# A change to a kernel

A Trainium2 kernel in raw Bass. Each change is traced through the code before it is run; then its result is given, and at the end why.

## The inputs

From the reference program:

~~~python
kernel_name = 'mk_sandwich_d2_jaxref_r8_ec12b3'
~~~

The reference program's inputs, by name, type and shape:

~~~text
L0_attn_x: float32 [4, 512, 256]
L0_attn_rms_w: float32 [256]
L0_attn_wq: float32 [256, 256]
L0_attn_bq: float32 [256]
L0_attn_wk: float32 [256, 256]
L0_attn_bk: float32 [256]
L0_attn_wv: float32 [256, 256]
L0_attn_bv: float32 [256]
L0_attn_wo: float32 [256, 256]
L0_attn_bo: float32 [256]
L0_ffn_Wg: float32 [256, 8]
L0_ffn_w1: float32 [8, 256, 1024]
L0_ffn_w2: float32 [8, 1024, 256]
L1_attn_W_qkv: float32 [768, 256]
L1_attn_W_proj: float32 [256, 256]
L1_ffn_gate_w: float32 [8, 256]
L1_ffn_w_gate: float32 [8, 128, 256]
L1_ffn_w_up: float32 [8, 128, 256]
L1_ffn_w_down: float32 [8, 256, 128]
L1_ffn_sh_gate: float32 [256, 256]
L1_ffn_sh_up: float32 [256, 256]
L1_ffn_sh_down: float32 [256, 256]
L1_ffn_se_gate_w: float32 [1, 256]
~~~

## The kernel

This version passes the check below. Parts that the changes do not touch are left out, as marked.

~~~python
from contextlib import ExitStack
import numpy as np
import concourse.bass as bass
from concourse import mybir
F32 = mybir.dt.float32
BF16 = mybir.dt.bfloat16
F32R = mybir.dt.float32r
I32 = mybir.dt.int32
U32 = mybir.dt.uint32
ALU = mybir.AluOpType
ACT = mybir.ActivationFunctionType
AX_X = mybir.AxisListType.X
P = 128
BATCH, SEQ, D = 4, 512, 256
HEADS, HD = 16, 16
# ... lines 16 to 20 left out
GROUPS = 4
HPG = HEADS // GROUPS
STEPS = BATCH * GROUPS
# ... lines 24 to 29 left out
CT = CAP // P
# ... lines 31 to 33 left out
def held(eng, gate, on, value):
    eng.wait_ge(on, value)
    eng.sem_inc(gate, 1)
class Joining:
    def __init__(self, nc, ctx, keep, tag, then_stats=True):
        self.nc, self.keep, self.then_stats = nc, keep, then_stats
        sb = lambda n, shape: ctx.enter_context(nc.sbuf_tensor(f"{tag}_{n}", shape, F32))
        sem = lambda n: ctx.enter_context(nc.semaphore(f"{tag}_{n}"))
# ... lines 42 to 48 left out
    def stats_of(self, src, n0, i):
        ins = self.nc.vector.bn_stats(self.stats[:, i, :],
                                      src[:, bass.ds(n0 + i, 1), :].rearrange("p a d -> p (a d)"))
# ... lines 52 to 109 left out
STACKS = 3
# ... lines 111 to 113 left out
def stack_buffers(sb, rope):
    q_tiles = HPG * (32 if rope else 64) // P
    return {"q_st": [sb(f"q_st{i}", [P, q_tiles, SEQ], F32R) for i in range(STACKS)],
            "k_st": [sb(f"k_st{i}", [P, HPG, SEQ], F32R) for i in range(STACKS)],
            "v": sb("v", [P, 2, TPB, HEADS, VW]), "nm": sb("nm", [P, q_tiles, TPB, P], F32R)}
def need(eng, sem, count):
    if count > 0:
        eng.wait_ge(sem, count)
def max_work(k):
# ... lines 123 to 128 left out
    return [(h, 0, h * P) for h in range(HPG)]
# ... lines 130 to 141 left out
def misc_plan(rope, q_tiles):
    start, done = {}, {}
    def put(name, T, s, done_T, done_s):
        start[name], done[name] = (T, s), (done_T, done_s)
# ... lines 146 to 155 left out
    for b in range(1, BATCH):
        T = (b - 1) * GROUPS
# ... lines 158 to 170 left out
    for b in range(BATCH - 1):
        T = (b + 1) * GROUPS
# ... lines 173 to 196 left out
    for name in sorted(start, key=lambda name: start[name]):
        T, at = start[name]
# ... lines 199 to 203 left out
        done_at.setdefault(done[name], []).append(name)
    return {name: (n % M_BANKS, n // M_BANKS) for n, name in enumerate(order)}, first, final, fills_at, done_at
def attention_phase(nc, keep, w, layer, route, w1=None, w2=None, early=None, stacks=None, wide=None):
    wide = wide or []
    rope = layer == 0
    scale = 2 * float(HD) ** -0.5 if rope else float(D) ** -0.5
    DIMS = HD // 2 if rope else HD
    SLOT = 32 if rope else 64
    Q_TILES = HPG * SLOT // P
    PER_TILE = HPG // Q_TILES
    ROWS = slice(2, 2 + 3 * DIMS)
    TILE_HEADS = P // DIMS
    PT = 2 * HEADS // TILE_HEADS
# ... lines 217 to 219 left out
    SHARED = TILE_HEADS // HPG
    FILL, FIRST, FINAL, FILLS_AT, DONE_AT = misc_plan(rope, Q_TILES)
    held_sems = []
    with ExitStack() as ctx:
        def sb(name, shape, dt=F32):
            return ctx.enter_context(nc.sbuf_tensor(f"a{layer}_{name}", shape, dt))
        def psum(name, shape, dt=F32):
            return ctx.enter_context(nc.psum_tensor(f"a{layer}_{name}", shape, dt))
        def sem(name):
            held_sems.append(nc.alloc_semaphore(name=f"a{layer}_{name}"))
            return held_sems[-1]
        if not rope:
            w_qk = sb("w_qk", [P, KC, 4, P])
            w_v, w_o = sb("w_v", [P, KC, D]), sb("w_o", [P, KC, D])
        identr = sb("identr", [P, P], F32R)
        if rope:
            w_qk, w_v, w_o, w_g, rms_w = early["qk"], early["v"], early["o"], early["g"], early["rms_w"]
            bias, bias_v, bias_o, rot = early["bias"], early["bias_v"], early["bias_o"], (early["rot1"], early["rot2"])
            part = [sb("part_q", [P, 2, SEQ]), sb("part_k", [P, 2, SEQ])]
            resid = sb("resid", [P, TPB, D])
        y_t = sb("y_t", [P, KC, SEQ])
        hi, lo = [[sb(f"{n}{i}", [P, SEQ], F32R) for i in range(2)] for n in ("hi", "lo")]
        stacks = stacks or stack_buffers(sb, rope)
        q_st, k_st, v, nm = stacks["q_st"], stacks["k_st"], stacks["v"], stacks["nm"]
        q_less = sb("q_less", [P, Q_TILES, SEQ], F32R)
        probs = sb("probs", [P, PROBS, SEQ])
        nmax = sb("nmax", [P, 2, TPB, HPG])
        pv_sb = sb("pv_sb", [P, SEQ])
        mask_f, masked_s = sb("mask_f", [P, SEQ]), [sb(f"masked_s{i}", [P, SEQ]) for i in range(2)]
        rsum = sb("rsum", [P, TPB, HPG])
        o_t = sb("o_t", [P, KC, SEQ])
        stats, moments = sb("stats", [P, TPB, 6]), sb("moments", [P, 2, TPB, 2])
        var_eps, inv = sb("var_eps", [P, 2, TPB]), sb("inv", [P, TPB])
        ps_a = [psum(f"ps_a{i}", [P, SEQ]) for i in range(A_BANKS)]
        ps_b = [psum(f"ps_b{i}", [P, SEQ]) for i in range(B_BANKS)]
        ps_pv = psum("ps_pv", [P, SEQ])
        ps_m = [psum(f"ps_m{i}", [P, SEQ]) for i in range(M_BANKS)]
        weights_in, cleared_rows, ones_in = sem("weights_in"), sem("cleared_rows"), sem("ones_in")
        mask_wide = sem("mask_wide")
        v_zeroed, v_ready, identr_ready = sem("v_zeroed"), sem("v_ready"), sem("identr_ready")
        y_first, y_ready = sem("y_first"), sem("y_ready")
# ... lines 261 to 267 stand in the diff
        centred, resid_ready = sem("centred"), sem("resid_ready")
        sub_stats, x_stats, sub_moments, x_moments = sem("sub_stats"), sem("x_stats"), sem("sub_moments"), sem("x_moments")
        sub_var, x_var, sub_root, x_root = sem("sub_var"), sem("x_var"), sem("sub_root"), sem("x_root")
        normed, joined = sem("normed"), sem("joined")
        wide_in, wide_hi, wide_lo = sem("wide_in"), sem("wide_hi"), sem("wide_lo")
        q_zeroed = sem("q_zeroed")
        gates, get_at = route["gates"], route["get_at"]
        if rope:
            n_stats, n_moments = sb("n_stats", [P, TILES, 6]), sb("n_moments", [P, TILES, 2])
            n_var, n_sq = sb("n_var", [P, TILES]), sb("n_sq", [P, TILES])
            ry_t = sb("ry_t", [P, KC, SEQ])
            logits, ex_in, expd = sb("logits", [P, TILES, E0]), sb("ex_in", [P, TILES, E0 + 2]), sb("expd", [P, TILES, E0 + 2])
            top, top_at, top_atf = sb("top", [P, TILES, 8]), sb("top_at", [P, TILES, 8], U32), sb("top_atf", [P, TILES, 2])
            total, inv_total = sb("total", [P, TILES]), sb("inv_total", [P, TILES])
            numbers = sb("numbers", [P, E0])
            hot, hot_sum = sb("hot", [P, 2, TILES, E0]), sb("hot_sum", [P, TILES, E0], BF16)
            prior = sb("prior", [P, TILES + 1, E0], BF16)
            before, ones = sb("before", [P, P], BF16), sb("ones", [P, P], BF16)
            picked, rank, fits = sb("picked", [P, 2, TILES, E0]), sb("rank", [P, 2, TILES]), sb("fits", [P, 2, TILES])
            slot, far, put_at = sb("slot", [P, 2, TILES]), sb("far", [P, 2, TILES]), sb("put_at", [P, 2, TILES], U32)
            n_chain, n_var_ready, n_root = sem("n_chain"), sem("n_var_ready"), sem("n_root")
            first_in, first_hi, first_lo, second_in = sem("first_in"), sem("first_hi"), sem("first_lo"), sem("second_in")
            route_consts, ry_ready, chain = sem("route_consts"), sem("ry_ready"), sem("chain")
            to_exp, exp_done, hot_ready = sem("to_exp"), sem("exp_done"), sem("hot_ready")
            slots_ready, scattered = sem("slots_ready"), sem("scattered")
        else:
            rows2 = [sb(f"rows2_{i}", [P, 2, D]) for i in range(DEEP)]
            c_stats, c_moments = sb("c_stats", [P, TPB, 6]), sb("c_moments", [P, 2, TPB, 2])
            c_var, c_inv = sb("c_var", [P, 2, TPB]), sb("c_inv", [P, TPB])
            gathered = [sem(f"gathered{i}") for i in range(DEEP)]
            scaled_done, summed, c_normed, c_joined = sem("scaled_done"), sem("summed"), sem("c_normed"), sem("c_joined")
            c_stats_done, c_moments_done, c_var_ready, c_root = [
                [sem(f"{n}{i}") for i in range(2)] for n in ("c_stats_done", "c_moments_done", "c_var_ready", "c_root")]
        SHARE = wide[0][1].shape[-1] // BATCH if wide else 1
        wide_raw = [sb(f"wide_raw{n}", [P, KC, SHARE]) for n in range(len(wide))]
        scratch = w["scratch"]
        def wide_cols(a, b):
            return a[:, :, b * SHARE:(b + 1) * SHARE]
        def bank(name):
            return ps_m[FILL[name][0]]
        def filled(eng, name):
            eng.wait_ge(m_full[FILL[name][0]], FILL[name][1] + 1)
        def emptied(eng, name):
# ... lines 311 to 316 stand in the diff
            return a.rearrange("p i h -> p (i h)")
        block = ctx.enter_context(nc.Block())
        @block.sync
        def _(sp):
            if not rope:
                for dst, src in ((w_qk[:, :, :, :], w["qk"]), (w_v[:, :, :], w["v"]), (w_o[:, :, :], w["o"])):
                    sp.dma_start(dst, src).then_inc(weights_in, 16)
            def store_pieces(b, at):
                j = ORDER[at]
                sp.wait_ge(pieces, b * PT + (at + 1))
                rows = slice(0, 2) if j < PT // 2 else slice(0, 3, 2)
                rest = 2 if j < PT // 2 else 1
                sp.dma_start(scratch[b % 2, j, rows].rearrange("r p s -> p r s"),
                             hi[at % 2][:, :].bitcast(F32).unsqueeze(1).to_broadcast([P, 2, SEQ]))\
                  .then_inc(pieces_out[at % 2], 16)
                sp.dma_start(scratch[b % 2, j, rest], lo[at % 2][:, :].bitcast(F32)).then_inc(pieces_out[at % 2], 16)
            def load_stacks(t):
                b, g = divmod(t, GROUPS)
                if g % SHARED == 0:
                    for i in range(2):
                        sp.wait_ge(pieces_out[i], 16 * b * PT + 32 * (g // SHARED + 1))
                if t >= STACKS:
                    sp.wait_ge(b_full, (t - STACKS + 1) * PROBS)
                elif not rope:
# ... lines 341 to 354 stand in the diff
                    slots = w["dispatched"][e * CAP:(e + 1) * CAP, :].rearrange("(p t) d -> p t d", t=CT)
                    a, n = at * CLEAR, min(CLEAR, CT - at * CLEAR)
                    sp.dma_start(slots[:, a:a + n, :], sub[:, TILES - CLEAR:TILES - CLEAR + n, :])\
# ... lines 358 to 364 stand in the diff
                load_stacks(t)
            for T in range(STEPS):
                b, g = divmod(T, GROUPS)
                if wide and g == 0:
                    if b > 0:
                        sp.wait_ge(wide_lo, b * len(wide))
                    for n, (src, _, _) in enumerate(wide):
                        sp.dma_start(wide_raw[n][:, :, :], wide_cols(src, b)).then_inc(wide_in, 16)
                if STACKS <= T + 1 < STEPS:
                    load_stacks(T + 1)
                if rope and T < 6:
                    clear_slots(3 * T, 3 * T + 3)
                if rope and T == 11:
                    sp.dma_start(w1["raw"][:, :, :], w["w1"][0].rearrange("(c p) f -> p c f", p=P)).then_inc(first_in, 16)
                if rope and T == 12:
                    sp.dma_start(w2["raw"][:, :, :], w["w2"][0].rearrange("(c p) d -> p c d", p=P)).then_inc(second_in, 16)
                if g in (1, 2) and b + 1 < BATCH:
                    for at in range(PT):
                        if (at == PT - 1) == (g == 2):
                            store_pieces(b + 1, at)
            if rope:
                sp.wait_ge(second_in, 16)
        @block.gpsimd
        def _(pool):
            def normalise(b, i):
                n = b * TPB + i
                if i == 0 and rope:
                    pool.wait_ge(n_chain, 5)
                elif i == 0:
                    pool.wait_ge(c_root[1], b + 1)
                if b == BATCH - 1 and i == 0 and rope:
                    pool.wait_ge(keep["cleared"], 16 * (E0 + 1) * -(-CT // CLEAR))
                nc.gpsimd.tensor_scalar(tile(sub, n), tile(x, n), mean[:, n:n + 1],
                                        (rin if rope else rstd)[:, n:n + 1], ALU.subtract, ALU.mult).then_inc(y_ready, 1)
            def causal(t, n):
                pool.wait_ge(exps, t * PROBS + (4, 8, 8, 10)[n])
                blocks = (probs[:, 0:4, 0:P], probs[:, 4:8, 0:P], probs[:, 4:8, 3 * P:SEQ],
                          probs[:, 8:10, :].rearrange("p k (h n) -> p (k h) n", h=2)[:, :, 0:P])[n]
                nc.gpsimd.affine_select(out=blocks, in_=blocks, compare_op=ALU.is_ge, fill=0.0, base=0,
                                        pattern=[[0, HPG], [1, P]], channel_multiplier=-1).then_inc(masked, 1)
# ... lines 405 to 437 left out
            def route_tables():
                nc.gpsimd.iota(numbers[:, :], [[1, E0]], base=0, channel_multiplier=0,
# ... lines 440 to 444 left out
                nc.gpsimd.affine_select(out=before[:, :], in_=before[:, :], compare_op=ALU.is_gt, fill=0.0, base=0,
# ... lines 446 to 488 left out
            for T in range(STEPS + 2):
                b, g = divmod(T, GROUPS)
                for s in range(MAXES):
# ... lines 492 to 502 left out
                    if rope and (T, s) in ((9, 1), (13, 0), (16, 8)):
                        root(1, (T - 8) // GROUPS)
# ... lines 505 to 518 left out
                        nc.gpsimd.tensor_tensor(w1["lo"][:, :, :], w1["raw"][:, :, :], w1["hi"][:, :, :].bitcast(F32),
                                                ALU.subtract).then_inc(first_lo, 1)
                    if rope and T == 14 and s in (3, 5, 7, 9):
                        scatter((s - 3) // 2)
                    if rope and T == 17 and s in (3, 5, 7, 9):
                        scatter(TPB + (s - 3) // 2)
                    if rope and b + 1 < BATCH:
                        if g == 1 and s == 6:
                            turn(b + 1, 0)
                        if g == 1 and s == 10:
                            lower(b + 1, 0)
                        if g == 2 and s == 3:
                            turn(b + 1, 1)
                        if g == 2 and s == 5:
                            lower(b + 1, 1)
                    if rope and 0 <= b - 1 and T < STEPS:
                        if g == 1 and s in (3, 4):
                            residual(b - 1, s - 3)
                        if g == 2 and s in (8, 9):
                            residual(b - 1, s - 6)
                    if wide and g == 2 and s in (4, 6) and b < BATCH:
                        n = s // 2 - 2
                        pool.wait_ge(wide_hi, b * len(wide) + n + 1)
                        nc.gpsimd.tensor_tensor(wide_cols(wide[n][2], b), wide_raw[n][:, :, :],
                                                wide_cols(wide[n][1], b).bitcast(F32), ALU.subtract).then_inc(wide_lo, 1)
            if rope:
                root(0, BATCH - 1)
                root(1, BATCH - 1)
                for n in range(2 * TPB, TILES):
                    scatter(n)
                pool.wait_ge(scattered, 16 * 2 * TILES)
        @block.scalar
        def _(act):
            def y_evac(b, c):
                name = ("yt", b, c)
                filled(act, name)
                if rope:
# ... lines 556 to 561 stand in the diff
                act.wait_ge(turned, b * 2 + which + 1)
                buffer_free(b, which)
                nc.scalar.copy(hi[which][:, :], part[which][:, 0, :]).then_inc(hi_done, 1)
            def upper_evac(b, j):
                name, at = ("pr", b, j), ORDER.index(j)
                filled(act, name)
                buffer_free(b, at)
                nc.scalar.copy(hi[at % 2][:, :], bank(name)[:, :]).then_inc(hi_done, 1)
            def v_evac(b, i):
                name = ("v", b, i)
                filled(act, name)
                if not rope and b < 2 and i == 0:
                    act.wait_ge(v_ready, 1)
                nc.scalar.copy(v[:, b % 2, 2 * i:2 * i + 2, :, 0:HD],
                               bank(name)[:, :].rearrange("p (i h d) -> p i h d", i=2, d=HD)).then_inc(free(name), 1)
            def less_evac(t, n):
                name = ("nm", t, n)
                filled(act, name)
                nc.scalar.copy(q_less[:, n, :], bank(name)[:, :]).then_inc(free(name), 1)
            def o_evac(b, c):
                name = ("ot", b, c)
                filled(act, name)
                if rope:
                    nc.scalar.activation(o_t[:, c, :], bank(name)[:, :], ACT.Identity,
                                         bias=bias_v[:, c:c + 1]).then_inc(free(name), 1)
                else:
                    nc.scalar.copy(o_t[:, c, :], bank(name)[:, :]).then_inc(free(name), 1)
            def out_evac(b, half):
                name = ("out", b, half)
                filled(act, name)
                n = b * TPB + 2 * half
                nc.scalar.copy(sub[:, n:n + 2, :], bank(name)[:, :].rearrange("p (i d) -> p i d", i=2))\
                    .then_inc(free(name), 1)
            def route_evac(b, c):
                name = ("rt", b, c)
                filled(act, name)
                if b > 0:
# ... lines 599 to 618 left out
            def level(which, like):
                shape = list(like.shape)
                source = keep["level"][:, which:which + 1]
                for _ in shape[2:]:
                    source = source.unsqueeze(1)
                return source.to_broadcast(shape)
            def clear_stack(i):
                nc.scalar.copy(k_st[i][:, :, :], level(0, k_st[i][:, :, :])).then_inc(cleared_rows, 1)
                nc.scalar.copy(q_st[i][:, :, :], level(0, q_st[i][:, :, :])).then_inc(q_zeroed, 1)
                act.wait_ge(cleared_rows, i + 1)
                for h in range(HPG):
                    base = h % PER_TILE * SLOT
                    rows = k_st[i][base:base + SLOT, h, :]
                    nc.scalar.copy(rows, keep["level"][base:base + SLOT, 1:2].to_broadcast([SLOT, SEQ])).then_inc(ones_in, 1)
            if not rope:
                clear_stack(0)
                nc.scalar.copy(nm[:, :, :, :], level(0, nm[:, :, :, :])).then_inc(v_zeroed, 1)
                for b in range(2):
                    for i in range(TPB):
                        nc.scalar.copy(v[:, b, i, :, HD:VW], level(0, v[:, b, i, :, HD:VW])).then_inc(v_zeroed, 1)
                act.wait_ge(v_zeroed, 2 * TPB + 1)
                for b in range(2):
                    last = nc.scalar.copy(v[:, b, :, :, HD:HD + 1].rearrange("p i h c -> p i (h c)"),
                                          level(1, v[:, b, :, :, HD:HD + 1].rearrange("p i h c -> p i (h c)")))
                last.then_inc(v_ready, 1)
                for i in range(1, STACKS):
                    clear_stack(i)
            if rope:
                act.wait_ge(keep["early_in"]["rms_w"], 16)
            for c in range(KC):
                y_evac(0, c)
            if rope:
                upper(0, 0)
                upper(0, 1)
            else:
                for j in ORDER[0:2]:
# ... lines 655 to 660 stand in the diff
            else:
                act.wait_ge(keep["early_in"]["bias_v"], 16)
            for T in range(STEPS + 2):
                b, g = divmod(T, GROUPS)
                for s in range(MAXES):
                    for name in DONE_AT.get((T, s), ()):
                        if name[0] == "nm":
                            less_evac(T - 1, name[2])
                    if prob_at(T, s):
                        t, k = prob_at(T, s)
                        act.wait_ge(b_full, t * PROBS + k + 1)
                        if k in (0, 4, 8):
                            need(act, pv_done, (t - 1) * 3 + (k // 4 + 1))
                        nc.scalar.activation(probs[:, k, :], ps_b[k % B_BANKS][:, :], ACT.Exp,
                                             scale=scale).then_inc(exps, 1)
                    for name in DONE_AT.get((T, s), ()):
                        if name[0] not in ("nm", "otr"):
                            evac(name)
                    if s == 6 and 0 <= T - 2 < STEPS:
                        act.wait_ge(pv_done, (T - 2) * 3 + 3)
                        if T - 3 >= 0:
                            filled(act, ("otr", T - 3, 0))
                        nc.scalar.copy(pv_sb[:, :], ps_pv[:, :]).then_inc(pv_copied, 1)
                    if rope and (T, s) in ((13, 6), (16, 9)):
                        route_exp((T - 13) // 3)
                    if rope and T == 13 and s == 6:
                        act.wait_ge(first_in, 16)
                        nc.scalar.copy(w1["hi"][:, :, :], w1["raw"][:, :, :]).then_inc(first_hi, 1)
                    if rope and b + 1 < BATCH:
                        if g == 1 and s == 8:
                            upper(b + 1, 0)
                        if g == 2 and s == 4:
                            upper(b + 1, 1)
                    if wide and g == 1 and s in (3, 6) and b < BATCH:
                        n = s // 3 - 1
                        act.wait_ge(wide_in, 32 * (b + 1))
# ... lines 697 to 708 left out
        def _(pe):
# ... lines 710 to 712 left out
            def max_unit(t, k):
# ... lines 714 to 716 left out
                for h, i, at in max_work(k):
                    wd = (i + 1) * P
                    last = nc.tensor.matmul(ps[:, at:at + wd], q_st[t % STACKS][:, h // PER_TILE, i * P:wd],
                                            k_st[t % STACKS][:, h, 0:wd], start=True, stop=(k < 10),
# ... lines 721 to 724 left out
            def prob_unit(t, k):
# ... lines 726 to 730 left out
                for h, j, at in prob_work(k):
                    wd = SEQ - j * P
                    last = nc.tensor.matmul(ps[:, at:at + wd], k_st[t % STACKS][:, h, j * P:(j + 1) * P],
                                            q_less[:, h // PER_TILE, j * P:SEQ], start=True, stop=True,
                                            skip_group_check=True)
                last.then_inc(b_full, 1)
            def less(t, n):
# ... lines 738 to 745 left out
                nc.tensor.matmul(ps[:, :], identr[:, :], q_st[t % STACKS][:, n, :], start=False, stop=True,
                                 skip_group_check=True).then_inc(m_full[FILL[name][0]], 1)
            def pv(t, j):
                b, g = divmod(t, GROUPS)
                for h in range(HPG):
# ... lines 751 to 753 left out
                    last = nc.tensor.matmul(ps_pv[h * VW:(h + 1) * VW, at:SEQ], v[:, b % 2, j, g * HPG + h, :], rhs,
# ... lines 755 to 763 left out
            def fill(name, half):
# ... lines 765 to 789 left out
                elif kind in ("yt", "ot", "rt"):
# ... lines 791 to 794 left out
                    else:
                        emptied(pe, ("otr", b * GROUPS + 2, 0))
                        emptied(pe, ("otr", b * GROUPS + 3, 0))
# ... lines 798 to 808 left out
                        last.then_inc(full, 1)
                else:
                    if kind == "out" and half == 0:
                        emptied(pe, ("ot", b, 0))
                        emptied(pe, ("ot", b, 1))
                    i = 2 * n + half
                    for c in range(KC):
                        last = nc.tensor.matmul(ps[:, half * D:(half + 1) * D],
                                                (y_t if kind == "v" else o_t)[:, c, i * P:(i + 1) * P],
                                                (w_v if kind == "v" else w_o)[:, c, :], start=(c == 0),
                                                stop=(c == KC - 1))
                    if half == 1:
                        last.then_inc(full, 1)
            if not rope:
                pe.wait_ge(weights_in, 16 * 3)
            def fill_whole(name):
                fill(name, 0)
                if name[0] in HALVED:
                    fill(name, 1)
            for i in range(TPB):
                pe.wait_ge(y_first, i + 1)
                for c in range(KC):
                    last = nc.tensor.transpose(bank(("yt", 0, c))[:, i * P:(i + 1) * P], sub[:, i, c * P:(c + 1) * P],
                                               ident[:, :])
                    if i == TPB - 1:
                        last.then_inc(m_full[FILL["yt", 0, c][0]], 1)
            for name in FIRST[KC:]:
                if rope and name in (("pr", 0, 0), ("v", 0, 0)):
                    pe.wait_ge(keep["early_in"]["qk" if name[0] == "pr" else "v"], 16)
                fill_whole(name)
            if rope:
                for n in ("o", "g"):
                    pe.wait_ge(keep["early_in"][n], 16)
            pe.wait_ge(identr_ready, 1)
            for T in range(STEPS + 2):
                for s in range(MAXES):
                    if T < STEPS:
# ... lines 846 to 852 stand in the diff
                    for name, half in FILLS_AT.get((T, s), ()):
                        fill(name, half)
                    if s == 2 and 0 <= T - 2 < STEPS:
                        if (T - 2) % GROUPS == 0:
                            emptied(pe, ("v", (T - 2) // GROUPS, 0))
                            emptied(pe, ("v", (T - 2) // GROUPS, 1))
                        pe.wait_ge(masked, (T - 2) * 4 + 3)
                        need(pe, pv_copied, T - 2)
                        pv(T - 2, 0).then_inc(pv_done, 1)
                        pv(T - 2, 1)
                        pv(T - 2, 3).then_inc(pv_done, 1)
                    if s == 5 and 0 <= T - 2 < STEPS:
                        pe.wait_ge(masked, (T - 2) * 4 + 4)
                        pv(T - 2, 2).then_inc(pv_done, 1)
            for name in FINAL:
                fill_whole(name)
        @block.vector
        def _(dve):
            def first_rows():
                for i in range(TPB):
                    nc.vector.tensor_scalar(tile(sub, i), tile(x, i), mean[:, i:i + 1], (rin if rope else rstd)[:, i:i + 1],
                                            ALU.subtract, ALU.mult).then_inc(y_first, 1)
            def small_constants():
                nc.vector.tensor_copy(identr[:, :], ident[:, :]).then_inc(identr_ready, 1)
                nc.vector.memset(mask_f[:, 0:SEQ - P], 0.0).then_inc(mask_wide, 1)
                nc.vector.tensor_copy(mask_f[:, SEQ - P:SEQ], mask_q[:, :]).then_inc(mask_wide, 1)
                dve.wait_ge(mask_wide, 2)
            def rotate(b, j):
                name = ("pr", b, j)
                filled(dve, name)
                if j % 2 == 0:
                    need(dve, pieces, (b - 1) * 2 + j // 2 + 1)
                nc.vector.scalar_tensor_tensor(part[j // 2][:, j % 2, :], bank(name)[:, :], bias[:, j:j + 1],
                                               rot[j % 2][:, :], ALU.add, ALU.mult).then_inc(free(name), 1)
                dve.wait_ge(free(name), FILL[name][1] + 1)
                dve.sem_inc(rotated, 1)
            def turn_first():
# ... lines 890 to 897 left out
            def lower_evac(b, j):
                name, at = ("pr", b, j), ORDER.index(j)
                dve.wait_ge(hi_done, b * PT + at + 1)
# ... lines 901 to 904 left out
            def project_evac(b, j):
                if rope:
                    rotate(b, j)
                else:
                    lower_evac(b, j)
            def unit_max(t, k):
# ... lines 911 to 929 left out
                nc.vector.tensor_reduce(nmax[:, t % 2, 0, :], ps[:, :].rearrange("p (h n) -> p h n", h=HPG), AX_X, ALU.max,
                                        negate=True).then_inc(a_free, 1)
            def split_max(t):
# ... lines 933 to 935 left out
                cols = nm[:, :, :, :].rearrange("p q i (h c) -> p q i h c", c=SLOT)
# ... lines 937 to 944 left out
            def o_norm(t):
                b, g = divmod(t, GROUPS)
                name = ("otr", t, 0)
                filled(dve, name)
                ps = bank(name)[:, :].rearrange("p (i h c) -> p i h c", h=HPG, c=VW)
                nc.vector.reciprocal(rsum[:, :, :], ps[:, :, :, HD]).then_inc(rsum_ready, 1)
                dve.wait_ge(rsum_ready, t + 1)
                nc.vector.tensor_tensor(
                    sub[:, b * TPB:(b + 1) * TPB, g * HPG * HD:(g + 1) * HPG * HD].rearrange("p i (h d) -> p i h d", d=HD),
                    ps[:, :, :, 0:HD],
                    rsum[:, :, :].unsqueeze(3).to_broadcast([P, TPB, HPG, HD]), ALU.mult).then_inc(free(name), 1)
# ... lines 956 to 1003 left out
            def choose_top(b):
                name = ("lg", b, 0)
                at = slice(b * TPB, (b + 1) * TPB)
# ... lines 1007 to 1013 left out
            def choose_at(b):
                at = slice(b * TPB, (b + 1) * TPB)
# ... lines 1016 to 1024 left out
            def count(b):
                at = slice(b * TPB, (b + 1) * TPB)
# ... lines 1027 to 1036 left out
            def place(b):
                name = ("rk", b, 0)
                at = slice(b * TPB, (b + 1) * TPB)
# ... lines 1040 to 1054 left out
            def weigh(b):
                at = slice(b * TPB, (b + 1) * TPB)
# ... lines 1057 to 1064 left out
            def first_variance():
# ... lines 1066 to 1075 left out
                at = slice(TPB, TILES)
                nc.vector.tensor_scalar(n_var[:, at], n_moments[:, at, 1], EPS, None, ALU.add).then_inc(n_var_ready, 1)
                nc.vector.tensor_copy(mean[:, at], n_moments[:, at, 0])
            def first_square():
                at = slice(TPB, TILES)
                dve.wait_ge(n_root, 1)
                nc.vector.tensor_tensor(n_sq[:, at], n_moments[:, at, 1], rstd[:, at], ALU.mult).then_inc(n_chain, 1)
                dve.wait_ge(n_chain, 3)
                nc.vector.tensor_tensor(n_sq[:, at], n_sq[:, at], rstd[:, at], ALU.mult).then_inc(n_chain, 1)
                dve.wait_ge(n_chain, 4)
                nc.vector.tensor_scalar(n_var[:, at], n_sq[:, at], EPS, None, ALU.add).then_inc(n_var_ready, 1)
            def first_scale():
                at = slice(TPB, TILES)
# ... lines 1089 to 1104 left out
                last.then_inc(c_moments_done[which], 1)
                dve.wait_ge(c_moments_done[which], b + 1)
                if which == 1:
                    nc.vector.tensor_copy(mean[:, b * TPB:(b + 1) * TPB], c_moments[:, 1, :, 0])
                nc.vector.tensor_scalar(c_var[:, which, :], c_moments[:, which, :, 1], EPS, None,
                                        ALU.add).then_inc(c_var_ready[which], 1)
            def combine_normalise(b, i):
                n = b * TPB + i
                if i == 0:
                    dve.wait_ge(c_root[0], b + 1)
                nc.vector.tensor_scalar(tile(sub, n), tile(sub, n), c_moments[:, 0, i, 0:1], c_inv[:, i:i + 1],
                                        ALU.subtract, ALU.mult).then_inc(c_normed, 1)
            def combine_add(b):
                n0 = b * TPB
                dve.wait_ge(c_normed, n0 + TPB)
                nc.vector.tensor_tensor(x[:, n0:n0 + TPB, :], x[:, n0:n0 + TPB, :], sub[:, n0:n0 + TPB, :],
                                        ALU.add).then_inc(c_joined, 1)
            def combine_stats(b, i):
                if i == 0:
                    dve.wait_ge(c_joined, b + 1)
                nc.vector.bn_stats(c_stats[:, i, :], tile(x, b * TPB + i)).then_inc(c_stats_done[1], 1)
            def evac(name):
                kind, b, n = name
                if kind == "pr":
                    project_evac(b, n)
                elif kind == "out" and rope:
                    out_evac(b, n)
                elif kind == "otr":
                    o_norm(b)
                elif kind == "lg":
                    choose_top(b)
                elif kind == "rk":
                    place(b)
            if rope:
                first_rows()
                small_constants()
# ... lines 1141 to 1152 stand in the diff
                small_constants()
                for i in range(TPB):
                    combine_sum(0, i)
                combine_variance(0, 0)
                for i in range(TPB):
                    combine_normalise(0, i)
                combine_add(0)
                for i in range(TPB):
                    combine_stats(0, i)
                combine_variance(1, 0)
                dve.wait_ge(c_root[1], 1)
                first_rows()
                for i in range(2):
                    combine_sum(1, i)
                for j in ORDER[0:2]:
                    project_evac(0, j)
                for i in range(2, TPB):
                    combine_sum(1, i)
                combine_variance(0, 1)
                for i in range(TPB):
                    combine_normalise(1, i)
                combine_add(1)
                for i in range(TPB):
                    combine_stats(1, i)
                combine_variance(1, 1)
                for j in ORDER[2:4]:
                    project_evac(0, j)
                dve.wait_ge(v_ready, 1)
            for T in range(STEPS + 2):
                b, g = divmod(T, GROUPS)
                for s in range(MAXES):
                    if T < STEPS:
                        unit_max(T, s)
                    for name in DONE_AT.get((T, s), ()):
                        evac(name)
                    if g == 3 and s in (6, 7, 8, 9) and 0 <= b - 1 and T < STEPS:
# ... lines 1189 to 1274 left out
def setup_phase(nc, keep, x_in, early, stacks, w):
    x, ident, identb = keep["x"], keep["ident"], keep["identb"]
    with ExitStack() as ctx:
        filled, built = ctx.enter_context(nc.semaphore("filled")), ctx.enter_context(nc.semaphore("built"))
        rows_zeroed = [ctx.enter_context(nc.semaphore(f"rows_zeroed{i}")) for i in range(STACKS)]
        ones_put, pads_zeroed = ctx.enter_context(nc.semaphore("ones_put")), ctx.enter_context(nc.semaphore("pads_zeroed"))
        q_st, k_st, v, nm = stacks["q_st"], stacks["k_st"], stacks["v"], stacks["nm"]
# ... lines 1282 to 1295 left out
        def _(act):
# ... lines 1297 to 1299 left out
            for i in (0, 2):
                act.wait_ge(rows_zeroed[i], 1)
                for h in range(HPG):
                    rows = slice(h * 32, h * 32 + 32)
                    nc.scalar.copy(k_st[i][rows, h, :], keep["level"][rows, 1:2].to_broadcast([32, SEQ])).then_inc(ones_put, 1)
        @block.vector
        def _(dve):
            nc.vector.memset(k_st[0][:, :, :].bitcast(F32), 0.0).then_inc(rows_zeroed[0], 1)
            nc.vector.memset(nm[:, :, :, :].bitcast(F32), 0.0).then_inc(pads_zeroed, 1)
            for i in range(STACKS):
                nc.vector.memset(q_st[i][:, :, :].bitcast(F32), 0.0).then_inc(pads_zeroed, 1)
            nc.vector.memset(v[:, :, :, :, HD:VW], 0.0).then_inc(pads_zeroed, 1)
            dve.wait_ge(pads_zeroed, 2 + STACKS)
            nc.vector.memset(v[:, :, :, :, HD:HD + 1], 1.0).then_inc(pads_zeroed, 1)
            dve.wait_ge(rows_zeroed[1], 1)
            for h in range(HPG):
                nc.vector.memset(k_st[1][h * 32:h * 32 + 32, h, :].bitcast(F32), 1.0).then_inc(ones_put, 1)
        @block.gpsimd
        def _(pool):
# ... lines 1319 to 1321 left out
            for i in (1, 2):
                nc.gpsimd.memset(k_st[i][:, :, :].bitcast(F32), 0.0).then_inc(rows_zeroed[i], 1)
# ... lines 1324 to 1327 left out
            for m in (ident, identb):
                nc.gpsimd.affine_select(out=m[:, :], in_=m[:, :], compare_op=ALU.not_equal, fill=1.0, base=0,
                                        pattern=[[-1, P]], channel_multiplier=1).then_inc(built, 1)
            nc.gpsimd.affine_select(out=keep["mask_q"][:, :], in_=keep["mask_q"][:, :], compare_op=ALU.is_ge, fill=NEG,
                                    base=0, pattern=[[-1, P]], channel_multiplier=1).then_inc(built, 1)
def norm_phase(nc, keep):
    x, mean, rstd, rin = keep["x"], keep["mean"], keep["rstd"], keep["rin"]
    lo, hi = 0, TPB
    with ExitStack() as ctx:
        def sb(n, shape, dt=F32):
            return ctx.enter_context(nc.sbuf_tensor(f"norm_{n}", shape, dt))
        def sem(n):
            return ctx.enter_context(nc.semaphore(f"norm_{n}"))
# ... lines 1341 to 1353 left out
        def _(dve):
            done = [0]
            def after(ins):
                done[0] += 1
                ins.then_inc(chain, 1)
                dve.wait_ge(chain, done[0])
# ... lines 1360 to 1394 left out
def expert_phase(nc, keep, w, w1, w2):
    ident = keep["ident"]
    PAIR = 2
# ... lines 1398 to 1401 left out
    with ExitStack() as ctx:
        def sb(n, shape, dt=F32):
            return ctx.enter_context(nc.sbuf_tensor(f"exp_{n}", shape, dt))
        def sem(n):
            return ctx.enter_context(nc.semaphore(f"exp_{n}"))
        def banks(n, count):
            return [ctx.enter_context(nc.psum_tensor(f"exp_ps_{n}{i}", [P, SEQ], F32)) for i in range(count)]
        rows = [sb(f"rows{i}", [P, CT, D]) for i in range(PAIR)]
# ... lines 1410 to 1424 left out
        def t_block(n):
            width = min(SEQ, KC * CAP - n * SEQ)
            return slice(0, width), slice(n * SEQ, n * SEQ + width)
        def load_rows(sp, e, p):
            sp.dma_start(rows[p][:, :, :], dispatched[bass.ds(e * CAP, CAP), :].rearrange(
# ... lines 1430 to 1439 left out
        def _(sp):
# ... lines 1441 to 1464 left out
            for n in range(O_FILLS):
                cols = slice(n * SEQ, min((n + 1) * SEQ, CT * D))
# ... lines 1467 to 1483 left out
        def _(act):
            def t_upper(it, p, n):
                src, dst = t_block(n)
                act.wait_ge(t_full, fills(it, p, T_FILLS, n + 1))
                nc.scalar.copy(x_t[0][:, dst], ps_t[(p * T_FILLS + n) % T_BANKS][:, src]).then_inc(t_hi, 1)
# ... lines 1489 to 1493 left out
            with act.Fori(0, E0 // PAIR) as it:
                for p in range(PAIR):
                    for n in range(U_FILLS):
                        f, half = divmod(n, 2)
# ... lines 1498 to 1507 left out
        def _(dve):
# ... lines 1509 to 1511 left out
            def t_lower(it, p, n):
                src, dst = t_block(n)
                dve.wait_ge(t_hi, fills(it, p, T_FILLS, n + 1))
                nc.vector.tensor_tensor(x_t[1][:, dst], ps_t[(p * T_FILLS + n) % T_BANKS][:, src],
                                        x_t[0][:, dst].bitcast(F32), ALU.subtract).then_inc(t_free, 1)
# ... lines 1517 to 1525 left out
            with dve.Fori(0, E0 // PAIR) as it:
                for p in range(PAIR):
                    for n in range(U_FILLS):
                        f, half = divmod(n, 2)
                        cols = slice(half * HALF, (half + 1) * HALF)
# ... lines 1531 to 1541 left out
        def _(pe):
            def transposes(it, p, fill):
                pe.wait_ge(t_free, fills(it, p, T_FILLS, fill + 1))
                bank = ps_t[(p * T_FILLS + fill) % T_BANKS]
                for n in range(4 * fill, min(4 * fill + 4, KC * CT)):
                    c, t = divmod(n, CT)
                    last = nc.tensor.transpose(bank[:, n % 4 * P:(n % 4 + 1) * P],
                                               rows[p % PAIR][:, t, c * P:(c + 1) * P], ident[:, :])
# ... lines 1550 to 1592 left out
def dense_phase(nc, keep, w, wide, out):
# ... lines 1594 to 1600 left out
    with ExitStack() as ctx:
# ... lines 1602 to 1605 left out
        def sem(n):
            return ctx.enter_context(nc.semaphore(f"dense_{n}"))
# ... lines 1608 to 1647 left out
        def _(pool):
            nc.gpsimd.iota(numbers[:, :], [[1, E1]], base=0, channel_multiplier=0,
# ... lines 1650 to 1654 left out
            for m in range(BLOCKS + 1):
                b, n = divmod(m, HB)
# ... lines 1657 to 1677 left out
        def _(act):
# ... lines 1679 to 1696 left out
            for m in range(BLOCKS + 1):
                b, n = divmod(m, HB)
# ... lines 1699 to 1726 left out
        def _(pe):
# ... lines 1728 to 1757 left out
            def hidden(m):
                b, n = divmod(m, HB)
# ... lines 1760 to 1773 left out
            def spread(m):
                b, n = divmod(m, HB)
# ... lines 1776 to 1783 left out
            def down(m):
                b, n = divmod(m, HB)
# ... lines 1786 to 1798 left out
            for m in range(BLOCKS + DOWN_LAG):
                b, n = divmod(m, HB)
# ... lines 1801 to 1816 left out
        def _(dve):
# ... lines 1818 to 1869 left out
            for m in range(BLOCKS + 1):
                b, n = divmod(m, HB)
# ... lines 1872 to 1920 left out
def program(nc, io, out):
    with ExitStack() as ctx:
        keep = keep_all(nc, ctx)
        scratch = [nc.dram_tensor(f"scratch{i}", (2, n, 3, P, SEQ), F32, kind="Internal").ap() for i, n in enumerate((2, 4))]
# ... lines 1925 to 1932 left out
        with ExitStack() as moe:
# ... lines 1934 to 1938 left out
            first = {n[3:]: a for n, a in io.items() if n.startswith("a0_")} | experts | {"scratch": scratch[0]}
            with ExitStack() as soon:
                early = {n: soon.enter_context(nc.sbuf_tensor(f"early_{n}", shape, F32))
                         for n, shape in (EARLY | SECOND).items()}
                stacks = stack_buffers(lambda n, shape, dt=F32: soon.enter_context(nc.sbuf_tensor(f"a0_{n}", shape, dt)), True)
# ... lines 1944 to 1950 left out
        attention_phase(nc, keep, {n[3:]: a for n, a in io.items() if n.startswith("a1_")}
                        | {"scratch": scratch[1], "results": results}, 1, route, wide=wide)
# ... lines 1953 to 1987 left out
~~~

## The check

Each version is built for the chip and then run in the instruction-level simulator with its race detector on. The run must end, and the outputs must be finite and agree with the reference within bounds. A version can fail by a data race, a semaphore race, a deadlock, NaN or inf, wrong values, a read of memory that it has not written, or a refusal by the build. The simulator fills memory that was never written with NaN and refuses most reads of bytes that still belong to an earlier tile.

## Change 1, to the kernel above

~~~diff
--- before.py
+++ after.py
@@ -261,7 +261,7 @@
         m_full, m_free = [[sem(f"{n}{i}") for i in range(M_BANKS)] for n in ("m_full", "m_free")]
         rotated, turned, hi_done, pieces = sem("rotated"), sem("turned"), sem("hi_done"), sem("pieces")
         pieces_out = [sem(f"pieces_out{i}") for i in range(2)]
-        stacked = [sem(f"stacked{i}") for i in range(STACKS)]
+        stacked, first_stack = [sem(f"stacked{i}") for i in range(STACKS)], [sem(f"first_stack{h}") for h in range(HPG)]
         a_full, a_free, b_full, exps = sem("a_full"), sem("a_free"), sem("b_full"), sem("exps")
         nm_hi, nm_ready = sem("nm_hi"), sem("nm_ready")
         masked, pv_done, pv_copied, rsum_ready = sem("masked"), sem("pv_done"), sem("pv_copied"), sem("rsum_ready")
@@ -311,6 +311,14 @@
             eng.wait_ge(m_free[FILL[name][0]], FILL[name][1] + 1)
         def free(name):
             return m_free[FILL[name][0]]
+        def load_head(eng, t, h, of_k, done):
+            b, g = divmod(t, GROUPS)
+            tile_no, at = divmod(g * HPG + h, TILE_HEADS)
+            base = h % PER_TILE * SLOT
+            rows = slice(base + ROWS.start, base + ROWS.stop)
+            dst = k_st[t % STACKS][rows, h, :] if of_k else q_st[t % STACKS][rows, h // PER_TILE, :]
+            src = scratch[b % 2, of_k * PT // 2 + tile_no].rearrange("r (d h) s -> r d h s", h=TILE_HEADS)
+            eng.dma_start(dst.bitcast(F32), src[:, :, at, :].rearrange("r d s -> (r d) s")).then_inc(done, 16)
         def tile(a, n):
             return a[:, n, :]
         def flat(a):
@@ -341,14 +349,8 @@
                     sp.wait_ge(q_zeroed, t + 1)
                     sp.wait_ge(ones_in, (t + 1) * HPG)
                 for h in range(HPG):
-                    tile_no, at = divmod(g * HPG + h, TILE_HEADS)
-                    base = h % PER_TILE * SLOT
-                    rows = slice(base + ROWS.start, base + ROWS.stop)
-                    for j, dst in ((tile_no, q_st[t % STACKS][rows, h // PER_TILE, :]),
-                                   (PT // 2 + tile_no, k_st[t % STACKS][rows, h, :])):
-                        src = scratch[b % 2, j].rearrange("r (d h) s -> r d h s", h=TILE_HEADS)
-                        sp.dma_start(dst.bitcast(F32), src[:, :, at, :].rearrange("r d s -> (r d) s"))\
-                          .then_inc(stacked[t % STACKS], 16)
+                    for of_k in range(2):
+                        load_head(sp, t, h, of_k, stacked[t % STACKS])
             def clear_slots(first, last):
                 for m in range(first, last):
                     e, at = divmod(m, 2)
@@ -358,7 +360,12 @@
                       .then_inc(keep["cleared"], 16)
             for at in range(2):
                 store_pieces(0, at)
-            load_stacks(0)
+            for i in range(2):
+                sp.wait_ge(pieces_out[i], 32)
+            if not rope:
+                sp.wait_ge(q_zeroed, 1)
+            for h in range(HPG):
+                load_head(sp, 0, h, 0, first_stack[h])
             for at in range(2, PT):
                 store_pieces(0, at)
             for t in range(1, STACKS):
@@ -556,6 +563,13 @@
                     nc.scalar.mul(y_t[:, c, :], bank(name)[:, :], rms_w[:, c:c + 1]).then_inc(free(name), 1)
                 else:
                     nc.scalar.copy(y_t[:, c, :], bank(name)[:, :]).then_inc(free(name), 1)
+            def first_keys():
+                for i in range(2):
+                    act.wait_ge(pieces_out[i], 32)
+                if not rope:
+                    act.wait_ge(ones_in, HPG)
+                for h in range(HPG):
+                    load_head(act, 0, h, 1, first_stack[h])
             def buffer_free(b, j):
                 need(act, pieces_out[j % 2], 32 * (b * PT // 2 + j // 2))
             def upper(b, which):
@@ -655,6 +669,7 @@
                     upper_evac(0, j)
             for i in range(2):
                 v_evac(0, i)
+            first_keys()
             if not rope:
                 for j in ORDER[2:4]:
                     upper_evac(0, j)
@@ -846,7 +861,10 @@
                         if s == 0:
                             if not rope and T < STACKS:
                                 pe.wait_ge(ones_in, (T + 1) * HPG)
-                            pe.wait_ge(stacked[T % STACKS], 16 * 2 * HPG * (T // STACKS + 1))
+                            if T > 0:
+                                pe.wait_ge(stacked[T % STACKS], 16 * 2 * HPG * (T // STACKS + min(T % STACKS, 1)))
+                        if T == 0 and s < HPG:
+                            pe.wait_ge(first_stack[s], 32)
                         max_unit(T, s)
                     if prob_at(T, s):
                         prob_unit(*prob_at(T, s))
@@ -1141,12 +1159,10 @@
                 first_variance()
                 for n in ("bias", "rot1", "rot2"):
                     dve.wait_ge(keep["early_in"][n], 16)
-                for j in range(2):
-                    project_evac(0, j)
-                first_square()
-                for j in range(2, 4):
+                for j in range(4):
                     project_evac(0, j)
                 turn_first()
+                first_square()
                 lower_first()
                 first_scale()
             else:
~~~

### Trace

1. Hunks in order.
- Adds four semaphores, `first_stack[0..3]`, beside the three `stacked`.
- Adds `load_head(eng, t, h, of_k, done)`: one DMA from `scratch` to `q_st` or `k_st`, incrementing `done` by 16.
- The `load_stacks` body calls it for both kinds on `stacked[t % STACKS]`.
- SP: `load_stacks(0)` becomes waits on `pieces_out` (32 each) and on `q_zeroed` (layer 1), then four q loads on `first_stack[h]`.
- ACT: new `first_keys`: waits on `pieces_out` and `ones_in`, then four k loads on `first_stack[h]`.
- ACT: `first_keys()` is called after the two `v_evac(0, i)`.
- PE: the `stacked` wait applies for T > 0 with a new count; T = 0 waits `first_stack[s]` for s < 4.
- DVE, layer 0: `first_square` moves after `turn_first`.

2. Is `load_head` the same address arithmetic? `divmod(g * HPG + h, TILE_HEADS)`, `base` and `rows` are copied. The piece index is `of_k * PT // 2 + tile_no`. In layer 0, DIMS = 8, TILE_HEADS = 16, PT = 2: q gives 0, k gives 1. In layer 1, DIMS = 16, TILE_HEADS = 8, PT = 4: q gives 0 + tile_no, k gives 2 + tile_no. The old constants were `tile_no` and `PT // 2 + tile_no`. Layer 0 rows are 2..25 of a 32-row slot (24 rows, source 3 x 8); layer 1 rows are 2..49 of 64 (48 rows, source 3 x 16). `scratch = w["scratch"]` is assigned before any block body runs. Shapes and names hold.

3. Counts on `stacked`. Each `load_stacks(t)` posts 8 DMAs, or 128. Slot 0 receives t = 3, 6, 9, 12, 15 only; slots 1 and 2 keep all of theirs. The PE waits `16 * 2 * HPG * (T // STACKS + min(T % STACKS, 1))`: T = 1 gives 128, T = 2 gives 128, T = 3 gives 128 * (1 + 0) = 128, T = 4 gives 256 (t = 1 and 4), T = 6 gives 256 (t = 3 and 6), T = 15 gives 640 (five loads). Each equals the loads issued for that slot so far. Can a later load fill an earlier count? Load t = 6 waits `b_full >= 40`, which the PE posts after T = 3's wait, so slot 0 is not refilled before the wait of 128 has passed.

4. `first_stack[h]` gets 16 from SP (q of head h) and 16 from ACT (k of head h). The PE waits 32, the sum of both. The Trainium skill page on DMA warns that two DMAs sharing a semaphore spoil a partial count; here the only wait is for the whole sum, so it implies both landed, whatever order the two issuing queues finish in. No third DMA touches this semaphore. Two issuing queues on one semaphore: the skill states no bar, and the arithmetic itself is unambiguous.

5. Does PE read a head before its wait? At T = 0, unit s runs after `first_stack[s] >= 32`, so heads 0..s are in. `max_unit` reads the heads in `max_work(k)`, whose branches for small k are left out. The printed tail is a final branch taking all heads with i = 0, and `k < 10` marks that unit as k = 10. Widths per head are 512, 384, 256 and 128. Four single 512 units, four single 384 units, two paired 256 units and one last unit make exactly 11. An ordering with k < 4 on head k fits; one with the paired units first would read head 1 at s = 0. That cannot be settled from the printed lines, though the sibling pattern in `causal` (counts 4, 8, 10) puts four whole-head units first. At s = 4 and later all four heads have been waited for. Stack 0's `less` and `prob_unit` come later still: the less evacuation is `less_evac(T - 1, ...)`, so t = 0 belongs to T = 1.

6. Layer 1 zeroing against the loads. `clear_stack(0)` posts `q_zeroed` after the q copy; SP waits 1 before q loads. The k copy posts `cleared_rows`, ACT waits it, then writes four ones blocks posting `ones_in`. `first_keys` waits `ones_in >= 4`. By then `clear_stack(1)` and `clear_stack(2)` have been issued too, with 8 more increments. Could those meet the 4? ScalarE is strict FIFO by the PSUM page, and the ones copies of stack 0 precede. The first four are stack 0's. SP no longer waits `ones_in` before stack 0, but it now writes only `q_st[0]` there, which `ones_in` does not guard. PE's own `ones_in >= 4` at T = 0 remains. In layer 0 the stacks are zeroed in `setup_phase`, an earlier block, and the old load had no wait either.

7. Scratch read by ACT. `store_pieces(0, 0)` and `(0, 1)` post 32 on each `pieces_out`. Could the store of at = 2 supply part of the 32 ACT waits for? SP waits both at 32 before issuing `store_pieces(0, 2)`, so the first 32 come from the right stores. These were also the waits in `load_stacks(0)`: `16 * 0 + 32 * (0 + 1)`. So both q piece and k piece 0 have landed for ACT as for SP.

8. Reuse afterwards. `load_stacks(3)` overwrites `k_st[0]` after `b_full >= 10`; those come from PE after all four `first_stack` waits, so ACT's DMAs have landed. Scratch half 0 is rewritten by `store_pieces(2, ...)` at T = 5 and 6, after SP passed `b_full` waits on later units. That is ordered through PE as well.

9. Deadlock in layer 1. ACT: upper_evac of ORDER[0:2], v_evac, then blocks on `pieces_out >= 32`. That needs SP's stores 0 and 1, needing `pieces` 1 and 2, which DVE posts from `project_evac` of ORDER[0:2] after `hi_done` 1 and 2, both already issued by ACT. DVE's preceding work (`combine_sum(1, 0..1)`, `first_rows`, the c_root waits) has no increment printed behind `first_keys`; no root call stands in ACT's printed preamble. SP's later stores 2 and 3 need ACT's evacuations after `first_keys`, which does not wait for them. No cycle. Layer 0: ACT needs `pieces` 1 from Pool's `lower(0, 0)` and 2 from `lower_first`, which needs `turn_first`, `first_square` and ACT's `upper`, all ahead of `first_keys`.

10. The DVE move. `first_square` waits `n_root >= 1`, then `n_chain` 3 and 4. The order of first_variance, first_square, first_scale among themselves is kept, so `n_chain` and `n_var_ready` counts are unchanged. Its buffers (`n_sq`, `n_var`, `n_moments`, `rstd`) are untouched by `rotate`, which writes `part`. Does `n_root` come from an engine that waits for `lower_first`? The pool has `root` helpers and its `normalise` waits `n_chain, 5`; the producing lines are left out. `n_root` must come after only `first_variance`, as before, and the move delays no `pieces` prerequisite except by that wait, which also stood before `lower_first` earlier. `turn_first` now runs sooner, right after all four rotations; its body is left out, but it still follows them.

11. ACT may issue DMAs: HWDGE serves SP and ACT, dtype is fp32 on both sides through `bitcast(F32)`, and the destination partitions run in dim 0. Semaphores grow by four per layer; the total cannot be formed from the printed lines, yet the named ones stay below the 256 on the core, of which some are reserved.

12. Weighing. No certain fault is met. The riskiest new access is ACT's write of `k_st[0]` and the PE read head by head; it is closed by `pe.wait_ge(first_stack[s], 32)`, provided unit s < 4 stays within heads 0..s. The likeliest failure would be a data race there through the unseen `max_work`. The forecast is a pass.

Verdict before the run: it passes the check (chance of passing: 86 in 100).

### Result

The version failed with a data race.

~~~text
RaceCondition: Single-core race (core 0)
READ(a0_q_st0) without proper synchronization with prior op WRITE(a0_q_st0) that updates a0_first_stack1 to 16, but this READ only waited on a0_first_stack1 >= 0. The prior op is SDMA packets on HWDGE queue of SP (qSPDynamicHW) engines 0,1,2,3,4,5,6,7,8,9,10,11 (#19 on engine 0).
Prior Instruction I-189 :  SP DMACopy out=[dt.float32@a0_q_st0_set+17408:[[512, 24], [1, 512]]] in=[dt.float32@scratch0_set+512:[[8192, 24], [1, 512]]] queue=qSPDynamicHW mode=Copy oob_is_err=True cce_op=AluOpType.bypass single_packet=False ant_dge_precooked=True  update:S[a0_first_stack1]+=16
Current Instruction I-1368 :  PE Matmult wait:S[a0_first_stack0]>=32 out=[dt.float32@a0_ps_a0_set:[[512, 128], [1, 512]]] in=[dt.float32r@a0_k_st0_set:[[2048, 128], [1, 512]], dt.float32r@a0_q_st0_set+384:[[512, 128], [1, 128]]] start_tensor_calc=True stop_tensor_calc=True tile_size=(128, 128) tile_position=(0, 0)  update:S[a0_a_full]++1
~~~

## Trying a fix

The PE matmul at unit 0 waited only `first_stack0 >= 32`, while SP's q load of head 1 posts `first_stack1`. In layer 0 `SLOT` is 32, so `Q_TILES` is 1 and `PER_TILE` is 4: all four heads share `q_st[0][:, 0, :]`. `max_unit` slices only its columns and reads all 128 partitions, heads 1 to 3 included. In layer 1 heads share a q tile in pairs. Step 5 treated q as private to a head, which only k is. Change 1's line `pe.wait_ge(first_stack[s], 32)` set this off. Before unit 0 every q load must have landed; k can stay per head. Posting q on `stacked[0]` supplies that without another semaphore and without making unit 0 wait for later heads' keys, as a wait on all four sums would.

~~~diff
--- before.py
+++ after.py
@@ -366,5 +366,5 @@
                 sp.wait_ge(q_zeroed, 1)
             for h in range(HPG):
-                load_head(sp, 0, h, 0, first_stack[h])
+                load_head(sp, 0, h, 0, stacked[0])
             for at in range(2, PT):
                 store_pieces(0, at)
@@ -862,8 +862,7 @@
                             if not rope and T < STACKS:
                                 pe.wait_ge(ones_in, (T + 1) * HPG)
-                            if T > 0:
-                                pe.wait_ge(stacked[T % STACKS], 16 * 2 * HPG * (T // STACKS + min(T % STACKS, 1)))
+                            pe.wait_ge(stacked[T % STACKS], 16 * HPG * (2 * (T // STACKS) + 1 + min(T % STACKS, 1)))
                         if T == 0 and s < HPG:
-                            pe.wait_ge(first_stack[s], 32)
+                            pe.wait_ge(first_stack[s], 16)
                         max_unit(T, s)
                     if prob_at(T, s):
~~~

Unit 0 now waits for 64 on `stacked[0]`, all four q loads, and each `first_stack` reaches 16 from its k load alone. Slot 0 then needs 192 at T = 3 and 320 at T = 6; slots 1 and 2 keep 128 and 256. The t = 3 loads follow PE's first wait through `b_full`. The remaining risk is an unseen `max_work` that reads a later head's keys in units 0 to 3, or a hidden second fault; a pass is likely. Chance of passing: 86 in 100.

The patched version passed the check.

The run confirms the added wait in the simulator with both layers in place; the patched version was not run on a chip. The patch cures the fault and keeps the split between SP and ACT and the waits per head for k. The try's "Before unit 0 every q load must have landed" is true of layer 0 only. In layer 1 head 0 needs the q of heads 0 and 1, so there the wait of 64 gives up an overlap with the other two.

## Why change 1 failed

A wait must cover every partition that the operand names, whichever head the result is for. The rule comes from the slice `q_st[t % STACKS][:, h // PER_TILE, i * P:wd]`. Before the change, one wait for all eight loads of the stack stood ahead of unit 0 and covered the whole plane.

On a chip this read is likely harmless in layer 0. `setup_phase` zeroes `q_st`, and the head-0 plane of `k_st` has zeros in partitions 34 to 57, so old or new finite q is multiplied by zero. No chip run was made.

The trace in hindsight. Step 5 went wrong at "`max_unit` reads the heads in `max_work(k)`": the q operand names all 128 partitions, so it also reads the other heads' rows of the plane. That heads 0..s are in before unit s is true, but it is not enough. The step asked only which heads' matmuls a unit issues. Step 4's count is right for the two loads of one head, but it says nothing of the other heads' q loads into the same plane. Step 12 rests on the same assumption as step 5; it names the left-out `max_work` branches as the risk, yet even a unit with only head 0 races.

Step 2 had already worked out 24 rows in a 32-row slot. Putting `base = h % PER_TILE * SLOT` beside that gives rows 2..25, 34..57, 66..89 and 98..121 of one plane, all read by unit 0. The failing run stopped in layer 0, before the pairs of layer 1 could show the same pattern. The counts in steps 3, 7 and 8 hold on recounting; in the patched version those of slot 0 are 64 higher.

To carry over. When one wait for a whole buffer is split into waits per head, list for each matmul operand the full partition range and plane it reads, and wait for every load that lands there, even rows meant to meet zeros.
